# Adapter, row and rank loads moved from the sync queue to the GpSimd queue, with the start-up order of the tensor, scalar and vector engines and the SBUF placement of two small tiles rearranged

A Trainium2 kernel in raw Bass, reviewed for correctness before it was run.

## The reference

~~~python
import numpy as np
import jax
import jax.numpy as jnp
def _softmax(x, axis=-1):
    return jax.nn.softmax(x, axis=axis)
def _gelu(x):
    return jax.nn.gelu(x, approximate=True)
def _silu(x):
    return jax.nn.silu(x)
def _sigmoid(x):
    return jax.nn.sigmoid(x)
def _layernorm(x, axis=-1, eps=1e-05):
    m = jnp.mean(x, axis=axis, keepdims=True)
    v = jnp.var(x, axis=axis, keepdims=True)
    return (x - m) / jnp.sqrt(v + eps)
def _scatter_add(tgt, idx, src, axis=0):
    return tgt.at[idx].add(src)
def _segment_sum(src, seg, n):
    return jax.ops.segment_sum(src, seg, n)
kernel_name = 'mk_cond_resid_d2_seqx_r2_60581c'
def setup_inputs(seed: int=0):
    np.random.seed(seed)
    _w = jnp.asarray
    def _rec_inputs():
        import jax
        import jax.numpy as jnp
        _rk = jax.random.key(seed)
        x = -7.109e-05 + 0.9999 * jax.random.normal(jax.random.fold_in(_rk, 1), (8, 512, 2048), jnp.float32)
        _lenS = 512 - jax.random.randint(jax.random.fold_in(_rk, 7), (8,), 0, max(1, 512 // 4) + 1, jnp.int32)
        _lenS2 = 512 - jax.random.randint(jax.random.fold_in(_rk, 8), (8,), 0, max(1, 512 // 4) + 1, jnp.int32)
        itok_B_4_50 = jax.random.randint(jax.random.fold_in(_rk, 11), (8,), 4, 51, jnp.int32)
        itok_B_0_23 = jax.random.randint(jax.random.fold_in(_rk, 12), (8,), 0, 24, jnp.int32)
        return (x, itok_B_4_50, itok_B_0_23)
    x, itok_B_4_50, itok_B_0_23 = _rec_inputs()
    def _L0_cond_setup():
        import jax, jax.numpy as jnp
        import numpy as np
        RANK = 16
        ALPHA = 16.0
        SCALING = ALPHA / RANK
        key = jax.random.key(seed)
        k1, k2, k3, k4 = jax.random.split(key, 4)
        batch, n_tok, d_in, d_out, n_adapters, rank = (8, 1024, 2048, 2048, 64, RANK)
        x = jax.random.normal(k1, (batch, n_tok, d_in), dtype=jnp.float32)
        A = jax.random.normal(k2, (n_adapters, d_out, rank), dtype=jnp.float32) * 0.02
        B = jax.random.normal(k3, (n_adapters, rank, d_in), dtype=jnp.float32)
        adapter_ids = jax.random.randint(k4, (batch,), 0, n_adapters, dtype=jnp.int32)
        return {'x': x, 'A': A, 'B': B, 'adapter_ids': adapter_ids}
    _L0_cond_all = _L0_cond_setup()
    _L0_cond_in = {k: v for k, v in _L0_cond_all.items() if k in ('A', 'B')}
    del _L0_cond_all
    def _L1_cond_setup():
        import jax, jax.numpy as jnp
        import numpy as np
        R = 16
        ALPHA = 32
        SCALING = ALPHA / R
        SLOTS = 32
        IN_F = 2048
        OUT_F = 2048
        B, T = (8, 512)
        key = jax.random.key(seed)
        k1, k2, k3, k4, k5, k6 = jax.random.split(key, 6)
        x = jax.random.normal(k1, (B, T, IN_F), dtype=jnp.float32)
        adapter_mapping = jax.random.randint(k2, (B,), 0, SLOTS, dtype=jnp.int32)
        W = jax.random.normal(k3, (OUT_F, IN_F), dtype=jnp.float32) * 0.02
        b = jax.random.normal(k4, (OUT_F,), dtype=jnp.float32) * 0.02
        lora_As = jax.random.normal(k5, (SLOTS, IN_F, R), dtype=jnp.float32) * 0.02
        lora_Bs = jax.random.normal(k6, (SLOTS, R, OUT_F), dtype=jnp.float32) * 0.02
        return {'x': x, 'adapter_mapping': adapter_mapping, 'W': W, 'b': b, 'lora_As': lora_As, 'lora_Bs': lora_Bs}
    _L1_cond_all = _L1_cond_setup()
    _L1_cond_in = {k: v for k, v in _L1_cond_all.items() if k in ('W', 'b', 'lora_As', 'lora_Bs')}
    del _L1_cond_all
    return {'x': x, 'itok_B_4_50': itok_B_4_50, 'itok_B_0_23': itok_B_0_23, 'L0_cond_A': _L0_cond_in['A'], 'L0_cond_B': _L0_cond_in['B'], 'L1_cond_W': _L1_cond_in['W'], 'L1_cond_b': _L1_cond_in['b'], 'L1_cond_lora_As': _L1_cond_in['lora_As'], 'L1_cond_lora_Bs': _L1_cond_in['lora_Bs']}
def reference(x, itok_B_4_50, itok_B_0_23, L0_cond_A, L0_cond_B, L1_cond_W, L1_cond_b, L1_cond_lora_As, L1_cond_lora_Bs):
    import jax
    import jax.numpy as jnp
    def _L0_cond_ref(x, A, B, adapter_ids):
        import jax, jax.numpy as jnp
        import numpy as np
        RANK = 16
        ALPHA = 16.0
        SCALING = ALPHA / RANK
        B_req = B[adapter_ids]
        A_req = A[adapter_ids]
        Bx = jnp.einsum('bni,bri->bnr', x, B_req)
        out = jnp.einsum('bnr,bor->bno', Bx, A_req)
        return out * SCALING
    def _L1_cond_ref(x, adapter_mapping, W, b, lora_As, lora_Bs):
        import jax, jax.numpy as jnp
        import numpy as np
        R = 16
        ALPHA = 32
        SCALING = ALPHA / R
        SLOTS = 32
        IN_F = 2048
        OUT_F = 2048
        B, T = (8, 512)
        base_out = jnp.einsum('bti,oi->bto', x, W) + b
        A = lora_As[adapter_mapping]
        Bm = lora_Bs[adapter_mapping]
        lora_h = jnp.einsum('bti,bir->btr', x, A)
        lora_out = jnp.einsum('btr,bro->bto', lora_h, Bm)
        return base_out + lora_out * SCALING
    x = x + _L0_cond_ref(x, L0_cond_A, L0_cond_B, itok_B_4_50)
    x = x + _L1_cond_ref(x, itok_B_0_23, L1_cond_W, L1_cond_b, L1_cond_lora_As, L1_cond_lora_Bs)
    return x
_drawn_inputs = setup_inputs
def setup_inputs(seed=0):
    import zlib
    import numpy as np
    out = dict(_drawn_inputs(seed))
    spreads = {}
    factors = {'L1_cond_b': 8.0}
    for name, (base, spread) in spreads.items():
        noise = np.random.default_rng([zlib.crc32(name.encode()), seed]).standard_normal(out[name].shape)
        drawn = base * np.exp(spread * noise) if base else spread * noise
        out[name] = jnp.asarray(drawn.astype(out[name].dtype))
    for name, factor in factors.items():
        out[name] = (out[name] * factor).astype(out[name].dtype)
    return out
~~~

## The kernel before

This version passed the check below.

~~~python
from contextlib import ExitStack
import concourse.bass as bass
from concourse import mybir
F32 = mybir.dt.float32
F32R = mybir.dt.float32r
I32 = mybir.dt.int32
ALU = mybir.AluOpType
ACT = mybir.ActivationFunctionType
P = 128
NB = 8
T = 512
D = 2048
C = D // P
R = 16
SCALE1 = 32.0 / R
DMA = 16
GROUPS = NB // 2
PRODUCTS = 7
H = C // 2
CH = H // 2
PER_GROUP = PRODUCTS * H
STEPS = GROUPS * PER_GROUP
W_BLOCKS = [((0, 0), (1, 1)), ((0, 0), (0, 1)), ((0, 0), None), ((1, 0), (0, 0)),
            ((0, 1), (1, 1)), ((1, 1), None), ((1, 0), (1, 1))]
W_SIGN = [ALU.add, ALU.add, None, ALU.subtract, ALU.subtract, None, ALU.add]
SUMMED = [0, 1, 3, 4, 6]
STAGED = [0, 1, 2, 5, 6]
STREAMED = [1, 2, 5, 6]
RANKED = [3, 4, 5, 6]
W_ONES, W_TWOS, W_PARTS = 3, 2, 2
X_PARTS = 6
BANKS = 4
X_LOAD_AT = (0, 1, 3, 5)
X_SUM_AT = (2, 4, 5, 6)
X_SPLIT_AT = (2, 4, 7, 7)
IMAGE = 32
def where(s):
    g, rest = divmod(s, PER_GROUP)
    return (g, *divmod(rest, H))
def turn(n):
    return 2 * (n // 2) + 1 - n % 2
def background(s):
    if s >= STEPS:
        return []
    g, i, o = where(s)
    if g:
        places = (0, 2, 4, 5)
        return [IMAGE + 16 * g + 4 * i + places.index(o)] if i < 4 and o in places else []
    if 1 <= s <= 16:
        return [2 * s - 2, 2 * s - 1]
    if 19 <= s <= 22:
        return [IMAGE + 2 * (s - 19), IMAGE + 2 * (s - 19) + 1]
    return [IMAGE + 8 + s - 24] if 24 <= s <= 31 else []
def chunk(z):
    return (None, z) if z < IMAGE else (turn((z - IMAGE) // 8), (z - IMAGE) % 8)
def streamed(z):
    n, k = chunk(z)
    return n is None or (k < 4) == (n % 2 == 1)
STEP_OF = {z: s for s in range(STEPS) for z in background(s)}
STREAM = {z: y for y, z in enumerate(z for z in sorted(STEP_OF) if streamed(z))}
CHUNK_OF_STREAM = {y: z for z, y in STREAM.items()}
FIRST = {STEP_OF[IMAGE + 8 * turn(n)]: n for n in range(NB)}
LAST = {STEP_OF[IMAGE + 8 * turn(n) + 7]: n for n in range(NB)}
IMAGE_LAST = {STEP_OF[8 * j + 7]: j for j in range(4)}
RANK_SPLIT = {(2, 7): 3, (4, 0): 4, (5, 0): 5, (6, 0): 6}
def has_sum(s):
    return 0 <= s < PER_GROUP and where(s)[1] in SUMMED
def sums_before(s):
    return sum(has_sum(t) for t in range(s))
def kept_in_slot(s):
    return sum(has_sum(t) for t in range(s % W_ONES, s + 1, W_ONES))
def rank_number(g, i):
    return len(RANKED) * g + RANKED.index(i)
def staged_number(p, r):
    g, i = divmod(p, PRODUCTS)
    return CH * (len(STAGED) * g + STAGED.index(i)) + r
def loads_in_slot(p, r):
    g, i = divmod(p, PRODUCTS)
    return 2 * (len(STREAMED) * g + STREAMED.index(i)) + r // 2
def last_staged(p, r):
    q = CH * p + r - 2
    while q // CH % PRODUCTS not in STAGED:
        q -= CH
    return q
def build(nc, x, ids0, ids1, a0, a0_down, b0, w, w_rows, bias, a1, b1, mask, w_sums, images, out):
    with ExitStack() as ctx:
        def sb(name, shape, dt, stack=ctx):
            return stack.enter_context(nc.sbuf_tensor(name, shape, dt))
        def bank(name):
            return ctx.enter_context(nc.psum_tensor(name, [P, T], F32))
        def sem(name):
            return ctx.enter_context(nc.semaphore(name))
        resident = [sb(f"resident{k}", [P, H, T], F32) for k in range(2)]
        x_stage = [sb(f"x_stage{k}", [P, 2, T], F32) for k in range(2)]
        w_one = [sb(f"w_one{k}", [P, H, P], F32) for k in range(W_ONES)]
        w_two = [sb(f"w_two{k}", [P, H, P], F32) for k in range(W_TWOS)]
        w_hi = [sb(f"w_hi{k}", [P, H, P], F32R) for k in range(W_PARTS)]
        w_lo = [sb(f"w_lo{k}", [P, H, P], F32R) for k in range(W_PARTS)]
        bg_raw = [sb(f"bg_raw{k}", [P, 2, T], F32) for k in range(2)]
        bg_hi = [sb(f"bg_hi{k}", [P, 2, T], F32R) for k in range(2)]
        bg_lo = [sb(f"bg_lo{k}", [P, 2, T], F32R) for k in range(2)]
        down_raw = [sb(f"down_raw{k}", [P, C, R], F32) for k in range(2)]
        down = sb("down", [P, C, 4, 2, R], F32R)
        bias_sb = sb("bias_sb", [P, C], F32)
        ids_sb = sb("ids_sb", [1, 2, NB], I32)
        sums = [sb(f"sums{k}", [P, H, T], F32) for k in range(2)]
        x_hi = [sb(f"x_hi{k}", [P, 2, T], F32R) for k in range(4)]
        x_lo = [sb(f"x_lo{k}", [P, 2, T], F32R) for k in range(4)]
        with ExitStack() as early:
            a0_raw = sb("a0_raw", [P, NB, C, R], F32, early)
            a1_raw = sb("a1_raw", [P, NB, C, R], F32, early)
            sb("first_tiles", [P, 2, T], F32, early)
            a0_hi = sb("a0_hi", [P, C, NB, R], F32R, early)
            a0_lo = sb("a0_lo", [P, C, NB, R], F32R, early)
            a0_rows = sb("a0_rows", [P, D // 2], F32, early)
            b1_rows = sb("b1_rows", [P, D // 2], F32, early)
            image = sb("image", [P, T], F32, early)
            mask_sb = sb("mask_sb", [P, P], F32, early)
            across = sb("across", [P, P], F32, early)
        for k in (4, 5):
            x_hi.append(sb(f"x_hi{k}", [P, 2, T], F32R))
            x_lo.append(sb(f"x_lo{k}", [P, 2, T], F32R))
        sums.append(sb("sums2", [P, H, T], F32))
        rank_raw = sb("rank_raw", [96, D // 2], F32)
        rank_w = sb("rank_w", [96, D // 2], F32R)
        rank_x = [sb(f"rank_x{k}", [96, T], F32R) for k in range(2)]
        rank_sum = sb("rank_sum", [2 * R, T], F32)
        a1_cols = sums[1][:, CH:H, :].rearrange("p o t -> p (o t)")
        acc = [bank(f"acc{k}") for k in range(BANKS)]
        down_ps = bank("down_ps")
        image_ps = [bank(f"image_ps{k}") for k in range(2)]
        ids_loaded = sem("ids_loaded")
        bias_loaded = sem("bias_loaded")
        adapters_loaded = sem("adapters_loaded")
        mask_loaded = sem("mask_loaded")
        rows_loaded = sem("rows_loaded")
        a1_ready = sem("a1_ready")
        across_done = sem("across_done")
        across_ready = sem("across_ready")
        a0_hi_ready = sem("a0_hi_ready")
        a0_ready = sem("a0_ready")
        image_done = sem("image_done")
        image_ready = sem("image_ready")
        image_stored = sem("image_stored")
        w_one_loaded = [sem(f"w_one_loaded{k}") for k in range(W_ONES)]
        w_two_loaded = [sem(f"w_two_loaded{k}") for k in range(W_TWOS)]
        w_summed = sem("w_summed")
        w_kept = [sem(f"w_kept{k}") for k in range(W_ONES)]
        w_hi_ready = sem("w_hi_ready")
        w_ready = sem("w_ready")
        resident_loaded = [[sem(f"resident_loaded{k}_{r}") for r in range(CH)] for k in range(2)]
        x_loaded = [sem(f"x_loaded{k}") for k in range(2)]
        x_summed = sem("x_summed")
        x_hi_ready = sem("x_hi_ready")
        x_ready = sem("x_ready")
        x_used = sem("x_used")
        step_done = sem("step_done")
        first_added = sem("first_added")
        bank_free = sem("bank_free")
        sum_loaded = [sem(f"sum_loaded{o}") for o in range(H)]
        out_stored = [sem(f"out_stored{o}") for o in range(H)]
        bg_loaded = [sem(f"bg_loaded{k}") for k in range(2)]
        bg_hi_ready = sem("bg_hi_ready")
        bg_ready = sem("bg_ready")
        bg_used = sem("bg_used")
        down_loaded = sem("down_loaded")
        down_hi_ready = sem("down_hi_ready")
        down_ready = sem("down_ready")
        down_copied = sem("down_copied")
        down_added = sem("down_added")
        rank_x_hi_ready = sem("rank_x_hi_ready")
        rank_x_ready = sem("rank_x_ready")
        rank_loaded = sem("rank_loaded")
        rank_hi_ready = sem("rank_hi_ready")
        rank_ready = sem("rank_ready")
        rank_done = sem("rank_done")
        block = ctx.enter_context(nc.Block())
        def f32(ap):
            return ap.bitcast(F32)
        def x_chunk(n, k, r):
            return x[n][:, H * k + 2 * r:H * k + 2 * r + 2, :]
        def x_source(p, r):
            i = p % PRODUCTS
            if i in STAGED:
                return x_stage[r % 2][:, :, :]
            return resident[1 if i == 3 else 0][:, 2 * r:2 * r + 2, :]
        def bg_source(z):
            n, k = chunk(z)
            if streamed(z):
                return bg_raw[STREAM[z] % 2][:, :, :]
            return resident[n % 2][:, 2 * (k % 4):2 * (k % 4) + 2, :]
        def rank_side(i):
            return (0 if i in (5, 6) else 1), (1 if i in (4, 5) else 0)
        @block.sync
        def _(sp):
            def load_w(s):
                g, i, o = where(s)
                one, two = W_BLOCKS[i]
                if s >= W_ONES:
                    sp.wait_ge(w_ready, s - W_ONES + 1)
                    if has_sum(s - W_ONES):
                        sp.wait_ge(w_kept[s % W_ONES], DMA * kept_in_slot(s - W_ONES))
                if g and two:
                    made = s % PER_GROUP
                    sp.wait_ge(w_kept[made % W_ONES], DMA * kept_in_slot(made))
                    source = w_sums[SUMMED.index(i), o]
                else:
                    source = w[H * one[1] + o][:, H * one[0]:H * (one[0] + 1), :]
                sp.dma_start(w_one[s % W_ONES][:, :, :], source).then_inc(w_one_loaded[s % W_ONES], DMA)
                if two and not g:
                    k = sums_before(s)
                    if k >= W_TWOS:
                        sp.wait_ge(w_summed, k - W_TWOS + 1)
                    sp.dma_start(w_two[k % W_TWOS][:, :, :], w[H * two[1] + o][:, H * two[0]:H * (two[0] + 1), :])\
                      .then_inc(w_two_loaded[k % W_TWOS], DMA)
            def keep_sum(s):
                if has_sum(s):
                    sp.wait_ge(w_summed, sums_before(s) + 1)
                    sp.dma_start(w_sums[SUMMED.index(where(s)[1]), where(s)[2]], w_one[s % W_ONES][:, :, :])\
                      .then_inc(w_kept[s % W_ONES], DMA)
            def load_resident(g, k, r):
                if g:
                    sp.wait_ge(x_summed, staged_number(PRODUCTS * (g - 1) + 5 + k, r) + 1)
                sp.dma_start(resident[k][:, 2 * r:2 * r + 2, :], x_chunk(2 * g + k, k, r))\
                  .then_inc(resident_loaded[k][r], DMA)
            def load_x(p, r):
                g, i = divmod(p, PRODUCTS)
                if i not in STREAMED:
                    return
                sp.wait_ge(x_ready, last_staged(p, r) + 1)
                source = x_chunk(2 * g + 1, 0, r) if i < 3 else x_chunk(2 * g, 1, r)
                sp.dma_start(x_stage[r % 2][:, :, :], source).then_inc(x_loaded[r % 2], DMA)
            def load_bg(z):
                if not streamed(z):
                    return
                y = STREAM[z]
                if y >= 2:
                    sp.wait_ge(bg_ready, CHUNK_OF_STREAM[y - 2] + 1)
                n, k = chunk(z)
                source = w_rows[k // 8][:, 2 * (k % 8):2 * (k % 8) + 2, :] if n is None \
                    else x_chunk(n, 1 - n % 2, k % 4)
                sp.dma_start(bg_raw[y % 2][:, :, :], source).then_inc(bg_loaded[y % 2], DMA)
            def load_sum(s):
                g, i, o = where(s)
                if i == 2:
                    if g:
                        sp.wait_ge(out_stored[o], DMA * (4 * g - 1))
                    elif o >= 2:
                        sp.wait_ge(image_done, 4)
                    sp.dma_start(sums[2][:, o, :], x[2 * g + 1][:, o, :]).then_inc(sum_loaded[o], DMA)
                if i == 4:
                    sp.wait_ge(out_stored[o], DMA * (4 * g + 1))
                    sp.dma_start(sums[2][:, o, :], x[2 * g][:, H + o, :]).then_inc(sum_loaded[o], DMA)
            def store(s):
                g, i, o = where(s)
                if i not in RANKED:
                    return
                side, half = rank_side(i)
                k = rank_number(g, i)
                sp.wait_ge(bank_free, s + 1)
                if k:
                    sp.wait_ge(out_stored[o], DMA * k)
                sp.dma_start(out[C * (2 * g + side) + H * half + o], sums[(2, 1, 2, 0)[i - 3]][:, o, :])\
                  .then_inc(out_stored[o], DMA)
            def adapter(layer, n, table):
                a = sp.value_load(ids_sb[0:1, layer, n:n + 1], min_val=0, max_val=table.shape[0] - 1)
                return table[bass.ds(a, 1)]
            def load_down(n):
                if turn(n):
                    sp.wait_ge(down_ready, turn(n))
                sp.dma_start(down_raw[0][:, :, :], adapter(0, n, b0).rearrange("u p c r -> (u p) c r"))\
                  .then_inc(down_loaded, DMA)
                sp.dma_start(down_raw[1][:, :, :], adapter(1, n, a1).rearrange("u p c r -> (u p) c r"))\
                  .then_inc(down_loaded, DMA)
            def load_rank(g, i):
                side, half = rank_side(i)
                n, cols = 2 * g + side, slice(D // 2 * half, D // 2 * (half + 1))
                if rank_number(g, i):
                    sp.wait_ge(rank_ready, rank_number(g, i))
                sp.wait_ge(image_stored, DMA * 4)
                up = adapter(1, n, b1).rearrange("u r d -> (u r) d")[:, cols]
                for row in range(0, 96, 2 * R):
                    sp.dma_start(rank_raw[row:row + R, :], images[R * n:R * (n + 1), cols]).then_inc(rank_loaded, DMA)
                    sp.dma_start(rank_raw[row + R:row + 2 * R, :], up).then_inc(rank_loaded, DMA)
            def load_rows(half):
                if half:
                    sp.wait_ge(image_ready, 2)
                cols = slice(D // 2 * half, D // 2 * (half + 1))
                for n in range(NB):
                    rows = slice(R * n, R * (n + 1))
                    sp.dma_start(a0_rows[rows, :], adapter(0, n, a0).rearrange("u r d -> (u r) d")[:, cols])\
                      .then_inc(rows_loaded, DMA)
                    sp.dma_start(b1_rows[rows, :], adapter(1, n, b1).rearrange("u r d -> (u r) d")[:, cols])\
                      .then_inc(rows_loaded, DMA)
            sp.dma_start(ids_sb[:, 0, :], ids0).then_inc(ids_loaded, DMA)
            sp.dma_start(ids_sb[:, 1, :], ids1).then_inc(ids_loaded, DMA)
            load_w(0)
            for r in range(CH):
                for k in range(2):
                    load_resident(0, k, r)
            load_w(1)
            sp.wait_ge(ids_loaded, 2 * DMA)
            for n in range(NB):
                sp.dma_start(a0_raw[:, n, :, :], adapter(0, n, a0_down).rearrange("u p c r -> (u p) c r"))\
                  .then_inc(adapters_loaded, DMA)
                sp.dma_start(a1_raw[:, n, :, :], adapter(1, n, a1).rearrange("u p c r -> (u p) c r"))\
                  .then_inc(adapters_loaded, DMA)
            sp.dma_start(mask_sb[:, :], mask).then_inc(mask_loaded, DMA)
            for z in background(1):
                load_bg(z)
            load_w(2)
            load_rows(0)
            sp.dma_start(bias_sb[:, :], bias).then_inc(bias_loaded, DMA)
            keep_sum(0)
            for s in range(STEPS):
                g, i, o = where(s)
                p = PRODUCTS * g + i
                keep_sum(s + 1)
                if s + W_ONES < STEPS:
                    load_w(s + W_ONES)
                if o in X_LOAD_AT and p + 1 < PRODUCTS * GROUPS:
                    load_x(p + 1, X_LOAD_AT.index(o))
                if g + 1 < GROUPS and i == 5 and o < CH:
                    load_resident(g + 1, 0, o)
                if g + 1 < GROUPS and i == 6 and o < 2:
                    load_resident(g + 1, 1, 2 * o)
                    load_resident(g + 1, 1, 2 * o + 1)
                if s >= 2:
                    store(s - 2)
                for z in background(s + 2):
                    load_bg(z)
                if s + 2 < STEPS:
                    load_sum(s + 2)
                if s - 2 in IMAGE_LAST:
                    j = IMAGE_LAST[s - 2]
                    sp.wait_ge(image_ready, j + 1)
                    sp.dma_start(images[:, T * j:T * (j + 1)], image[:, :]).then_inc(image_stored, DMA)
                    if j == 1:
                        load_rows(1)
                if s + 4 in FIRST:
                    load_down(FIRST[s + 4])
                if i + 1 in RANKED and o == 3:
                    load_rank(g, i + 1)
            for s in (STEPS - 2, STEPS - 1):
                store(s)
            for o in range(H):
                sp.wait_ge(out_stored[o], DMA * 4 * GROUPS)
        @block.tensor
        def _(pe):
            def multiply_chunk(z):
                pe.wait_ge(bg_ready, z + 1)
                n, k = chunk(z)
                hi, lo = bg_hi[z % 2], bg_lo[z % 2]
                if n is None:
                    j, k = divmod(k, 8)
                    ps = image_ps[j % 2]
                    if k == 0 and j >= 2:
                        pe.wait_ge(image_ready, j - 1)
                    if z == 0:
                        pe.wait_ge(a0_ready, 1)
                    for u in range(2):
                        c = 2 * k + u
                        wa = [t[:, c, :, :].rearrange("p n r -> p (n r)") for t in (a0_hi, a0_lo)]
                        pe.matmul(ps[:, :], wa[0], hi[:, u, :], start=(c == 0), stop=False)
                        pe.matmul(ps[:, :], wa[1], hi[:, u, :], start=False, stop=False)
                        mm = pe.matmul(ps[:, :], wa[0], lo[:, u, :], start=False, stop=False)
                    mm.then_inc(bg_used, 1)
                    if k == 7:
                        pe.wait_ge(across_ready, 1)
                        pe.wait_ge(rows_loaded, 2 * NB * DMA * (j // 2 + 1))
                        pe.matmul(ps[:, :], across[:, :], b1_rows[:, T * (j % 2):T * (j % 2 + 1)],
                                  start=False, stop=True).then_inc(image_done, 1)
                    return
                if k == 0:
                    pe.wait_ge(down_ready, turn(n) + 1)
                    if turn(n):
                        pe.wait_ge(down_added, turn(n))
                for u in range(2):
                    c = 2 * k + u
                    weights = down[:, c, :, :, :].rearrange("p h l r -> p (h l r)")
                    pe.matmul(down_ps[:, :], weights, hi[:, u, :], start=(c == 0), stop=False)
                    mm = pe.matmul(down_ps[:, :], weights, lo[:, u, :], start=False, stop=(c == C - 1))
                mm.then_inc(bg_used, 1)
            def add_rank(s):
                g, i, o = where(s)
                if i not in RANKED:
                    return
                side, half = rank_side(i)
                if o == 0:
                    pe.wait_ge(rank_ready, rank_number(g, i) + 1)
                    pe.wait_ge(rank_x_ready, turn(2 * g + side) + 1)
                if i != 6:
                    pe.wait_ge(first_added, 24 * g + 8 * (i - 3) + o + 1)
                pe.matmul(acc[s % BANKS][:, :], rank_w[:, P * o:P * (o + 1)], rank_x[side][:, :],
                          start=False, stop=True, skip_group_check=True).then_inc(rank_done, 1)
            def step(s):
                g, i, o = where(s)
                p = PRODUCTS * g + i
                ps, ws = acc[s % BANKS], s % W_PARTS
                zs = background(s)
                if s >= BANKS:
                    pe.wait_ge(bank_free, s - BANKS + 1)
                pe.wait_ge(w_ready, s + 1)
                for c in range(H):
                    q = CH * p + c // 2
                    if o == 0 and c % 2 == 0:
                        pe.wait_ge(x_ready, q + 1)
                    hi, lo = x_hi[q % X_PARTS][:, c % 2, :], x_lo[q % X_PARTS][:, c % 2, :]
                    pe.matmul(ps[:, :], w_hi[ws][:, c, :], hi, start=(c == 0), stop=False)
                    pe.matmul(ps[:, :], w_hi[ws][:, c, :], lo, start=False, stop=False)
                    mm = pe.matmul(ps[:, :], w_lo[ws][:, c, :], hi, start=False, stop=(c == H - 1))
                    if o == H - 1 and c in (1, 3):
                        mm.then_inc(x_used, 1)
                    if c == H - 1:
                        mm.then_inc(step_done, 1)
                    if c == 1 and len(zs) > 0:
                        multiply_chunk(zs[0])
                    if c == 3 and s >= 1:
                        add_rank(s - 1)
                    if c == 5 and len(zs) > 1:
                        multiply_chunk(zs[1])
            step(0)
            pe.wait_ge(adapters_loaded, 2 * NB * DMA)
            pe.wait_ge(a1_ready, 1)
            for c in range(C):
                mm = pe.matmul(down_ps[:, 0:P], a1_cols[:, P * c:P * (c + 1)], a0_raw[:, :, c, :], start=(c == 0), stop=(c == C - 1))
            mm.then_inc(across_done, 1)
            for s in range(1, STEPS):
                step(s)
            add_rank(STEPS - 1)
        @block.scalar
        def _(act):
            def split_w(s):
                g, i, o = where(s)
                if has_sum(s):
                    act.wait_ge(w_summed, sums_before(s) + 1)
                else:
                    act.wait_ge(w_one_loaded[s % W_ONES], DMA * (s // W_ONES + 1))
                if s >= W_PARTS:
                    act.wait_ge(step_done, s - W_PARTS + 1)
                act.activation(w_hi[s % W_PARTS][:, :, :], w_one[s % W_ONES][:, :, :], ACT.Copy).then_inc(w_hi_ready, 1)
            def split_x(p, r):
                i, q = p % PRODUCTS, CH * p + r
                if i in STAGED:
                    act.wait_ge(x_summed, staged_number(p, r) + 1)
                else:
                    act.wait_ge(resident_loaded[1 if i == 3 else 0][r], DMA * (p // PRODUCTS + 1))
                if q >= X_PARTS:
                    before, part = divmod(q - X_PARTS, CH)
                    if part < 2:
                        act.wait_ge(x_used, 2 * before + part + 1)
                    else:
                        act.wait_ge(step_done, H * (before + 1))
                if q in (4, 5):
                    act.wait_ge(across_done, 1)
                    act.wait_ge(a0_ready, 1)
                act.activation(x_hi[q % X_PARTS][:, :, :], x_source(p, r), ACT.Copy).then_inc(x_hi_ready, 1)
            def split_bg(z):
                n, k = chunk(z)
                if streamed(z):
                    act.wait_ge(bg_loaded[STREAM[z] % 2], DMA * (STREAM[z] // 2 + 1))
                else:
                    act.wait_ge(resident_loaded[n % 2][k % 4], DMA * (n // 2 + 1))
                if z >= 2:
                    act.wait_ge(bg_used, z - 1)
                act.activation(bg_hi[z % 2][:, :, :], bg_source(z), ACT.Copy).then_inc(bg_hi_ready, 1)
            def split_down(n):
                act.wait_ge(down_loaded, 2 * DMA * (turn(n) + 1))
                if turn(n):
                    act.wait_ge(down_added, turn(n))
                act.activation(down[:, :, 0, 0, :], down_raw[0][:, :, :], ACT.Copy)
                act.activation(down[:, :, 0, 1, :], down_raw[1][:, :, :], ACT.Copy, scale=SCALE1).then_inc(down_hi_ready, 1)
            def copy_down(n):
                act.wait_ge(bg_used, IMAGE + 8 * (turn(n) + 1))
                if turn(n) == 0:
                    act.wait_ge(image_stored, 4 * DMA)
                else:
                    act.wait_ge(rank_x_ready, turn(n))
                act.activation(rank_sum[:, :], down_ps[2 * R:4 * R, :], ACT.Copy).then_inc(down_copied, 1)
            def split_rank_x(n):
                act.wait_ge(down_added, turn(n) + 1)
                if n >= 2:
                    act.wait_ge(rank_done, 32 * (n // 2) - (0 if n % 2 == 0 else 16))
                act.activation(rank_x[n % 2][0:2 * R, :], rank_sum[:, :], ACT.Copy)
                act.activation(rank_x[n % 2][2 * R:4 * R, :], rank_sum[:, :], ACT.Copy).then_inc(rank_x_hi_ready, 1)
            def split_rank(g, i):
                m = rank_number(g, i)
                act.wait_ge(rank_loaded, 6 * DMA * (m + 1))
                if m:
                    act.wait_ge(rank_done, H * m)
                act.activation(rank_w[:, :], rank_raw[:, :], ACT.Copy).then_inc(rank_hi_ready, 1)
            split_w(0)
            for r in range(CH):
                split_x(0, r)
            act.wait_ge(adapters_loaded, 2 * NB * DMA)
            act.activation(a1_cols.rearrange("p (c n r) -> p c n r", c=C, n=NB),
                           a1_raw[:, :, :, :].rearrange("p n c r -> p c n r"), ACT.Copy).then_inc(a1_ready, 1)
            act.activation(a0_hi[:, :, :, :], a0_raw[:, :, :, :].rearrange("p n c r -> p c n r"), ACT.Copy)\
               .then_inc(a0_hi_ready, 1)
            for s in range(STEPS):
                g, i, o = where(s)
                p = PRODUCTS * g + i
                if s + 1 < STEPS:
                    split_w(s + 1)
                if o in X_SPLIT_AT[:2] and p + 1 < PRODUCTS * GROUPS:
                    split_x(p + 1, X_SPLIT_AT.index(o))
                if s - 1 in LAST:
                    copy_down(LAST[s - 1])
                for z in background(s + 1):
                    split_bg(z)
                if s - 1 in LAST:
                    split_rank_x(LAST[s - 1])
                if s + 1 in FIRST:
                    split_down(FIRST[s + 1])
                if (i, o) in RANK_SPLIT:
                    split_rank(g, RANK_SPLIT[i, o])
                if o == X_SPLIT_AT[2] and p + 1 < PRODUCTS * GROUPS:
                    split_x(p + 1, 2)
                    split_x(p + 1, 3)
        @block.vector
        def _(dve):
            def sum_w(s):
                if not has_sum(s):
                    return
                k, one = sums_before(s), w_one[s % W_ONES][:, :, :]
                dve.wait_ge(w_one_loaded[s % W_ONES], DMA * (s // W_ONES + 1))
                dve.wait_ge(w_two_loaded[k % W_TWOS], DMA * (k // W_TWOS + 1))
                dve.tensor_tensor(one, one, w_two[k % W_TWOS][:, :, :], W_SIGN[where(s)[1]]).then_inc(w_summed, 1)
            def split_w(s):
                dve.wait_ge(w_hi_ready, s + 1)
                dve.tensor_tensor(w_lo[s % W_PARTS][:, :, :], w_one[s % W_ONES][:, :, :],
                                  f32(w_hi[s % W_PARTS][:, :, :]), ALU.subtract).then_inc(w_ready, 1)
            def sum_x(p, r):
                g, i = divmod(p, PRODUCTS)
                if i not in STAGED:
                    return
                stage, cs = x_stage[r % 2][:, :, :], slice(2 * r, 2 * r + 2)
                if i == 0:
                    for k in range(2):
                        dve.wait_ge(resident_loaded[k][r], DMA * (g + 1))
                    if CH * p + r >= 2:
                        dve.wait_ge(x_ready, last_staged(p, r) + 1)
                    dve.tensor_tensor(stage, resident[0][:, cs, :], resident[1][:, cs, :], ALU.add).then_inc(x_summed, 1)
                    return
                dve.wait_ge(x_loaded[r % 2], DMA * (loads_in_slot(p, r) + 1))
                dve.tensor_tensor(stage, stage, resident[1 if i in (2, 6) else 0][:, cs, :],
                                  ALU.subtract if i in (1, 6) else ALU.add).then_inc(x_summed, 1)
            def split_x(p, r):
                q = CH * p + r
                dve.wait_ge(x_hi_ready, q + 1)
                dve.tensor_tensor(x_lo[q % X_PARTS][:, :, :], x_source(p, r),
                                  f32(x_hi[q % X_PARTS][:, :, :]), ALU.subtract).then_inc(x_ready, 1)
            def split_bg(z):
                dve.wait_ge(bg_hi_ready, z + 1)
                dve.tensor_tensor(bg_lo[z % 2][:, :, :], bg_source(z), f32(bg_hi[z % 2][:, :, :]), ALU.subtract)\
                   .then_inc(bg_ready, 1)
            def add(s):
                g, i, o = where(s)
                ps = acc[s % BANKS][:, :]
                a0, b1, mid = (t[:, o, :] for t in sums)
                if i != 6:
                    dve.wait_ge(step_done, s + 1)
                if i == 0:
                    if g:
                        dve.wait_ge(out_stored[o], DMA * 4 * g)
                    dve.tensor_tensor(a0, ps, resident[0][:, o, :], ALU.add)
                    dve.tensor_tensor(b1, ps, resident[1][:, o, :], ALU.add).then_inc(bank_free, 1)
                if i == 1:
                    dve.tensor_tensor(b1, b1, ps, ALU.add).then_inc(bank_free, 1)
                if i == 2:
                    dve.wait_ge(sum_loaded[o], DMA * (2 * g + 1))
                    dve.tensor_tensor(mid, mid, ps, ALU.add)
                    dve.tensor_tensor(b1, b1, ps, ALU.subtract).then_inc(bank_free, 1)
                if i == 3:
                    dve.tensor_tensor(a0, a0, ps, ALU.add).then_inc(first_added, 1)
                if i == 4:
                    dve.wait_ge(sum_loaded[o], DMA * (2 * g + 2))
                    dve.tensor_tensor(mid, mid, ps, ALU.add).then_inc(first_added, 1)
                if i == 5:
                    dve.tensor_tensor(a0, a0, ps, ALU.subtract).then_inc(first_added, 1)
            def complete(s):
                g, i, o = where(s)
                if i not in RANKED:
                    return
                tile, f = sums[(2, 1, 2, 0)[i - 3]][:, o, :], H * rank_side(i)[1] + o
                dve.wait_ge(rank_done, H * rank_number(g, i) + o + 1)
                dve.scalar_tensor_tensor(out=tile, in0=acc[s % BANKS][:, :], scalar=bias_sb[:, f:f + 1], in1=tile,
                                         op0=ALU.add, op1=ALU.add).then_inc(bank_free, 1)
            def split_down(n):
                dve.wait_ge(down_hi_ready, turn(n) + 1)
                dve.tensor_tensor(down[:, :, 1, 0, :], down_raw[0][:, :, :], f32(down[:, :, 0, 0, :]), ALU.subtract)
                dve.scalar_tensor_tensor(out=down[:, :, 1, 1, :], in0=down_raw[1][:, :, :], scalar=SCALE1,
                                         in1=f32(down[:, :, 0, 1, :]), op0=ALU.mult, op1=ALU.subtract)\
                   .then_inc(down_ready, 1)
            def add_down(n):
                dve.wait_ge(down_copied, turn(n) + 1)
                dve.tensor_tensor(rank_sum[:, :], down_ps[0:2 * R, :], rank_sum[:, :], ALU.add).then_inc(down_added, 1)
            def split_rank_x(n):
                dve.wait_ge(rank_x_hi_ready, turn(n) + 1)
                dve.tensor_tensor(rank_x[n % 2][4 * R:6 * R, :], rank_sum[:, :], f32(rank_x[n % 2][0:2 * R, :]),
                                  ALU.subtract).then_inc(rank_x_ready, 1)
            def split_rank(g, i):
                dve.wait_ge(rank_hi_ready, rank_number(g, i) + 1)
                lo = rank_w[2 * R:4 * R, :]
                dve.tensor_tensor(lo, rank_raw[2 * R:4 * R, :], f32(lo), ALU.subtract).then_inc(rank_ready, 1)
            sum_w(0)
            sum_x(0, 0)
            split_w(0)
            split_x(0, 0)
            for r in range(1, CH):
                sum_x(0, r)
                split_x(0, r)
            sum_w(1)
            dve.memset(f32(down[:, :, 2:4, :, :]), 0.0)
            dve.wait_ge(a0_hi_ready, 1)
            dve.tensor_tensor(a0_lo[:, :, :, :], a0_raw[:, :, :, :].rearrange("p n c r -> p c n r"),
                              f32(a0_hi[:, :, :, :]), ALU.subtract).then_inc(a0_ready, 1)
            dve.wait_ge(bias_loaded, DMA)
            for s in range(STEPS):
                g, i, o = where(s)
                p = PRODUCTS * g + i
                if s >= 1:
                    add(s - 1)
                if s + 1 < STEPS:
                    split_w(s + 1)
                if p + 1 < PRODUCTS * GROUPS:
                    if o in X_SUM_AT:
                        sum_x(p + 1, X_SUM_AT.index(o))
                    if o in X_SPLIT_AT[:2]:
                        split_x(p + 1, X_SPLIT_AT.index(o))
                if s - 1 in LAST:
                    add_down(LAST[s - 1])
                sum_w(s + 2)
                for z in background(s + 1):
                    split_bg(z)
                if s >= 1:
                    complete(s - 1)
                if s == 1:
                    dve.wait_ge(across_done, 1)
                    dve.wait_ge(mask_loaded, DMA)
                    dve.tensor_tensor(across[:, :], down_ps[:, 0:P], mask_sb[:, :], ALU.mult).then_inc(across_ready, 1)
                if s - 1 in IMAGE_LAST:
                    j = IMAGE_LAST[s - 1]
                    dve.wait_ge(image_done, j + 1)
                    dve.wait_ge(rows_loaded, 2 * NB * DMA * (j // 2 + 1))
                    if j:
                        dve.wait_ge(image_stored, DMA * j)
                    dve.tensor_tensor(image[:, :], image_ps[j % 2][:, :], a0_rows[:, T * (j % 2):T * (j % 2 + 1)],
                                      ALU.add).then_inc(image_ready, 1)
                if s - 1 in LAST:
                    split_rank_x(LAST[s - 1])
                if s + 1 in FIRST:
                    split_down(FIRST[s + 1])
                if (i, o) in RANK_SPLIT:
                    split_rank(g, RANK_SPLIT[i, o])
                if o == X_SPLIT_AT[2] and p + 1 < PRODUCTS * GROUPS:
                    split_x(p + 1, 2)
                    split_x(p + 1, 3)
            add(STEPS - 1)
            complete(STEPS - 1)
def kernel(x, itok_B_4_50, itok_B_0_23, L0_cond_A, L0_cond_B, L1_cond_W, L1_cond_b,
           L1_cond_lora_As, L1_cond_lora_Bs):
    import numpy as np
    import concourse.bacc as bacc
    from concourse.bass_utils import run_bass_kernel_spmd
    def laid(a, shape, order):
        return np.ascontiguousarray(np.asarray(a).reshape(shape).transpose(order))
    n0, n1 = L0_cond_A.shape[0], L1_cond_lora_As.shape[0]
    arrays = {
        "x": laid(x, (NB, T, C, P), (0, 3, 2, 1)),
        "ids0": laid(itok_B_4_50, (1, NB), (0, 1)),
        "ids1": laid(itok_B_0_23, (1, NB), (0, 1)),
        "a0": laid(L0_cond_A, (n0, D, R), (0, 2, 1)),
        "a0_down": laid(L0_cond_A, (n0, C, P, R), (0, 2, 1, 3)),
        "b0": laid(L0_cond_B, (n0, R, C, P), (0, 3, 2, 1)),
        "w": laid(L1_cond_W, (C, P, C, P), (0, 3, 2, 1)),
        "w_rows": laid(L1_cond_W, (D // T, T, C, P), (0, 3, 2, 1)),
        "bias": laid(L1_cond_b, (C, P), (1, 0)),
        "a1": laid(L1_cond_lora_As, (n1, C, P, R), (0, 2, 1, 3)),
        "b1": laid(L1_cond_lora_Bs, (n1, R, D), (0, 1, 2)),
        "mask": np.kron(np.eye(NB), np.full((R, R), SCALE1)).astype(np.float32),
    }
    nc = bacc.Bacc("TRN2", target_bir_lowering=False, num_devices=1, dynamic_dma_scratch_size=1024)
    aps = [nc.dram_tensor(name, a.shape, mybir.dt.from_np(a.dtype), kind="ExternalInput").ap()
           for name, a in arrays.items()]
    w_sums = nc.dram_tensor("w_sums", (len(SUMMED), H, P, H, P), F32, kind="Internal").ap()
    images = nc.dram_tensor("images", (P, D), F32, kind="Internal").ap()
    out = nc.dram_tensor("out", (NB * C, P, T), F32, kind="ExternalOutput").ap()
    build(nc, *aps, w_sums, images, out)
    got = run_bass_kernel_spmd(nc, [arrays], core_ids=[0]).results[0]["out"]
    return np.ascontiguousarray(got.reshape(NB, C, P, T).transpose(0, 3, 1, 2)).reshape(NB, T, D)
~~~

## The change

The sync queue carried the weight and activation stream as well as every id-dependent load, so small gathers delayed the large transfers at start-up. The change gives the id-dependent loads their own issuing engine and splits the adapter semaphore into `a0_loaded` and `a1_loaded`. It also lets the tensor engine run steps 0 and 1 before it needs the adapter cross product. The scalar and vector prologues are reordered so that the first weight, activation and background splits are ready sooner, and `bias_sb` and `ids_sb` move behind the overlaid region.

~~~diff
--- before.py
+++ after.py
@@ -100,10 +100,8 @@
         bg_hi = [sb(f"bg_hi{k}", [P, 2, T], F32R) for k in range(2)]
         bg_lo = [sb(f"bg_lo{k}", [P, 2, T], F32R) for k in range(2)]
         down_raw = [sb(f"down_raw{k}", [P, C, R], F32) for k in range(2)]
         down = sb("down", [P, C, 4, 2, R], F32R)
-        bias_sb = sb("bias_sb", [P, C], F32)
-        ids_sb = sb("ids_sb", [1, 2, NB], I32)
         sums = [sb(f"sums{k}", [P, H, T], F32) for k in range(2)]
         x_hi = [sb(f"x_hi{k}", [P, 2, T], F32R) for k in range(4)]
         x_lo = [sb(f"x_lo{k}", [P, 2, T], F32R) for k in range(4)]
         with ExitStack() as early:
@@ -124,15 +122,19 @@
         rank_raw = sb("rank_raw", [96, D // 2], F32)
         rank_w = sb("rank_w", [96, D // 2], F32R)
         rank_x = [sb(f"rank_x{k}", [96, T], F32R) for k in range(2)]
         rank_sum = sb("rank_sum", [2 * R, T], F32)
+        sb("after_images", [P, T // 2], F32)
+        bias_sb = sb("bias_sb", [P, C], F32)
+        ids_sb = sb("ids_sb", [1, 2, NB], I32)
         a1_cols = sums[1][:, CH:H, :].rearrange("p o t -> p (o t)")
         acc = [bank(f"acc{k}") for k in range(BANKS)]
         down_ps = bank("down_ps")
         image_ps = [bank(f"image_ps{k}") for k in range(2)]
         ids_loaded = sem("ids_loaded")
         bias_loaded = sem("bias_loaded")
-        adapters_loaded = sem("adapters_loaded")
+        a0_loaded = sem("a0_loaded")
+        a1_loaded = sem("a1_loaded")
         mask_loaded = sem("mask_loaded")
         rows_loaded = sem("rows_loaded")
         a1_ready = sem("a1_ready")
         across_done = sem("across_done")
@@ -261,56 +263,17 @@
                 if k:
                     sp.wait_ge(out_stored[o], DMA * k)
                 sp.dma_start(out[C * (2 * g + side) + H * half + o], sums[(2, 1, 2, 0)[i - 3]][:, o, :])\
                   .then_inc(out_stored[o], DMA)
-            def adapter(layer, n, table):
-                a = sp.value_load(ids_sb[0:1, layer, n:n + 1], min_val=0, max_val=table.shape[0] - 1)
-                return table[bass.ds(a, 1)]
-            def load_down(n):
-                if turn(n):
-                    sp.wait_ge(down_ready, turn(n))
-                sp.dma_start(down_raw[0][:, :, :], adapter(0, n, b0).rearrange("u p c r -> (u p) c r"))\
-                  .then_inc(down_loaded, DMA)
-                sp.dma_start(down_raw[1][:, :, :], adapter(1, n, a1).rearrange("u p c r -> (u p) c r"))\
-                  .then_inc(down_loaded, DMA)
-            def load_rank(g, i):
-                side, half = rank_side(i)
-                n, cols = 2 * g + side, slice(D // 2 * half, D // 2 * (half + 1))
-                if rank_number(g, i):
-                    sp.wait_ge(rank_ready, rank_number(g, i))
-                sp.wait_ge(image_stored, DMA * 4)
-                up = adapter(1, n, b1).rearrange("u r d -> (u r) d")[:, cols]
-                for row in range(0, 96, 2 * R):
-                    sp.dma_start(rank_raw[row:row + R, :], images[R * n:R * (n + 1), cols]).then_inc(rank_loaded, DMA)
-                    sp.dma_start(rank_raw[row + R:row + 2 * R, :], up).then_inc(rank_loaded, DMA)
-            def load_rows(half):
-                if half:
-                    sp.wait_ge(image_ready, 2)
-                cols = slice(D // 2 * half, D // 2 * (half + 1))
-                for n in range(NB):
-                    rows = slice(R * n, R * (n + 1))
-                    sp.dma_start(a0_rows[rows, :], adapter(0, n, a0).rearrange("u r d -> (u r) d")[:, cols])\
-                      .then_inc(rows_loaded, DMA)
-                    sp.dma_start(b1_rows[rows, :], adapter(1, n, b1).rearrange("u r d -> (u r) d")[:, cols])\
-                      .then_inc(rows_loaded, DMA)
-            sp.dma_start(ids_sb[:, 0, :], ids0).then_inc(ids_loaded, DMA)
-            sp.dma_start(ids_sb[:, 1, :], ids1).then_inc(ids_loaded, DMA)
             load_w(0)
             for r in range(CH):
                 for k in range(2):
                     load_resident(0, k, r)
             load_w(1)
-            sp.wait_ge(ids_loaded, 2 * DMA)
-            for n in range(NB):
-                sp.dma_start(a0_raw[:, n, :, :], adapter(0, n, a0_down).rearrange("u p c r -> (u p) c r"))\
-                  .then_inc(adapters_loaded, DMA)
-                sp.dma_start(a1_raw[:, n, :, :], adapter(1, n, a1).rearrange("u p c r -> (u p) c r"))\
-                  .then_inc(adapters_loaded, DMA)
-            sp.dma_start(mask_sb[:, :], mask).then_inc(mask_loaded, DMA)
             for z in background(1):
                 load_bg(z)
             load_w(2)
-            load_rows(0)
+            sp.dma_start(mask_sb[:, :], mask).then_inc(mask_loaded, DMA)
             sp.dma_start(bias_sb[:, :], bias).then_inc(bias_loaded, DMA)
             keep_sum(0)
             for s in range(STEPS):
                 g, i, o = where(s)
@@ -334,18 +297,62 @@
                 if s - 2 in IMAGE_LAST:
                     j = IMAGE_LAST[s - 2]
                     sp.wait_ge(image_ready, j + 1)
                     sp.dma_start(images[:, T * j:T * (j + 1)], image[:, :]).then_inc(image_stored, DMA)
-                    if j == 1:
-                        load_rows(1)
+            for s in (STEPS - 2, STEPS - 1):
+                store(s)
+            for o in range(H):
+                sp.wait_ge(out_stored[o], DMA * 4 * GROUPS)
+        @block.gpsimd
+        def _(pool):
+            def adapter(layer, n, table):
+                a = pool.value_load(ids_sb[0:1, layer, n:n + 1], min_val=0, max_val=table.shape[0] - 1)
+                return table[bass.ds(a, 1)]
+            def load_down(n):
+                if turn(n):
+                    pool.wait_ge(down_ready, turn(n))
+                pool.dma_start(down_raw[0][:, :, :], adapter(0, n, b0).rearrange("u p c r -> (u p) c r"))\
+                    .then_inc(down_loaded, DMA)
+                pool.dma_start(down_raw[1][:, :, :], adapter(1, n, a1).rearrange("u p c r -> (u p) c r"))\
+                    .then_inc(down_loaded, DMA)
+            def load_rank(g, i):
+                side, half = rank_side(i)
+                n, cols = 2 * g + side, slice(D // 2 * half, D // 2 * (half + 1))
+                if rank_number(g, i):
+                    pool.wait_ge(rank_ready, rank_number(g, i))
+                pool.wait_ge(image_stored, DMA * 4)
+                up = adapter(1, n, b1).rearrange("u r d -> (u r) d")[:, cols]
+                for row in range(0, 96, 2 * R):
+                    pool.dma_start(rank_raw[row:row + R, :], images[R * n:R * (n + 1), cols])\
+                        .then_inc(rank_loaded, DMA)
+                    pool.dma_start(rank_raw[row + R:row + 2 * R, :], up).then_inc(rank_loaded, DMA)
+            def load_rows(half):
+                if half:
+                    pool.wait_ge(image_ready, 2)
+                cols = slice(D // 2 * half, D // 2 * (half + 1))
+                for n in range(NB):
+                    rows = slice(R * n, R * (n + 1))
+                    pool.dma_start(a0_rows[rows, :], adapter(0, n, a0).rearrange("u r d -> (u r) d")[:, cols])\
+                        .then_inc(rows_loaded, DMA)
+                    pool.dma_start(b1_rows[rows, :], adapter(1, n, b1).rearrange("u r d -> (u r) d")[:, cols])\
+                        .then_inc(rows_loaded, DMA)
+            pool.dma_start(ids_sb[:, 0, :], ids0).then_inc(ids_loaded, DMA)
+            pool.dma_start(ids_sb[:, 1, :], ids1).then_inc(ids_loaded, DMA)
+            pool.wait_ge(ids_loaded, 2 * DMA)
+            for n in range(NB):
+                pool.dma_start(a0_raw[:, n, :, :], adapter(0, n, a0_down).rearrange("u p c r -> (u p) c r"))\
+                    .then_inc(a0_loaded, DMA)
+            for n in range(NB):
+                pool.dma_start(a1_raw[:, n, :, :], adapter(1, n, a1).rearrange("u p c r -> (u p) c r"))\
+                    .then_inc(a1_loaded, DMA)
+            for half in range(2):
+                load_rows(half)
+            for s in range(STEPS):
+                g, i, o = where(s)
                 if s + 4 in FIRST:
                     load_down(FIRST[s + 4])
                 if i + 1 in RANKED and o == 3:
                     load_rank(g, i + 1)
-            for s in (STEPS - 2, STEPS - 1):
-                store(s)
-            for o in range(H):
-                sp.wait_ge(out_stored[o], DMA * 4 * GROUPS)
         @block.tensor
         def _(pe):
             def multiply_chunk(z):
                 pe.wait_ge(bg_ready, z + 1)
@@ -419,14 +426,15 @@
                         add_rank(s - 1)
                     if c == 5 and len(zs) > 1:
                         multiply_chunk(zs[1])
             step(0)
-            pe.wait_ge(adapters_loaded, 2 * NB * DMA)
+            step(1)
+            pe.wait_ge(a0_loaded, NB * DMA)
             pe.wait_ge(a1_ready, 1)
             for c in range(C):
                 mm = pe.matmul(down_ps[:, 0:P], a1_cols[:, P * c:P * (c + 1)], a0_raw[:, :, c, :], start=(c == 0), stop=(c == C - 1))
             mm.then_inc(across_done, 1)
-            for s in range(1, STEPS):
+            for s in range(2, STEPS):
                 step(s)
             add_rank(STEPS - 1)
         @block.scalar
         def _(act):
@@ -491,24 +499,29 @@
                 act.activation(rank_w[:, :], rank_raw[:, :], ACT.Copy).then_inc(rank_hi_ready, 1)
             split_w(0)
             for r in range(CH):
                 split_x(0, r)
-            act.wait_ge(adapters_loaded, 2 * NB * DMA)
+            split_w(1)
+            act.wait_ge(a0_loaded, NB * DMA)
+            act.activation(a0_hi[:, :, :, :], a0_raw[:, :, :, :].rearrange("p n c r -> p c n r"), ACT.Copy)\
+               .then_inc(a0_hi_ready, 1)
+            for z in background(1):
+                split_bg(z)
+            act.wait_ge(a1_loaded, NB * DMA)
             act.activation(a1_cols.rearrange("p (c n r) -> p c n r", c=C, n=NB),
                            a1_raw[:, :, :, :].rearrange("p n c r -> p c n r"), ACT.Copy).then_inc(a1_ready, 1)
-            act.activation(a0_hi[:, :, :, :], a0_raw[:, :, :, :].rearrange("p n c r -> p c n r"), ACT.Copy)\
-               .then_inc(a0_hi_ready, 1)
             for s in range(STEPS):
                 g, i, o = where(s)
                 p = PRODUCTS * g + i
-                if s + 1 < STEPS:
+                if 1 <= s < STEPS - 1:
                     split_w(s + 1)
                 if o in X_SPLIT_AT[:2] and p + 1 < PRODUCTS * GROUPS:
                     split_x(p + 1, X_SPLIT_AT.index(o))
                 if s - 1 in LAST:
                     copy_down(LAST[s - 1])
-                for z in background(s + 1):
-                    split_bg(z)
+                if s:
+                    for z in background(s + 1):
+                        split_bg(z)
                 if s - 1 in LAST:
                     split_rank_x(LAST[s - 1])
                 if s + 1 in FIRST:
                     split_down(FIRST[s + 1])
@@ -582,8 +595,10 @@
                 g, i, o = where(s)
                 if i not in RANKED:
                     return
                 tile, f = sums[(2, 1, 2, 0)[i - 3]][:, o, :], H * rank_side(i)[1] + o
+                if rank_number(g, i) == 0 and o == 0:
+                    dve.wait_ge(bias_loaded, DMA)
                 dve.wait_ge(rank_done, H * rank_number(g, i) + o + 1)
                 dve.scalar_tensor_tensor(out=tile, in0=acc[s % BANKS][:, :], scalar=bias_sb[:, f:f + 1], in1=tile,
                                          op0=ALU.add, op1=ALU.add).then_inc(bank_free, 1)
             def split_down(n):
@@ -605,38 +620,45 @@
                 dve.tensor_tensor(lo, rank_raw[2 * R:4 * R, :], f32(lo), ALU.subtract).then_inc(rank_ready, 1)
             sum_w(0)
             sum_x(0, 0)
             split_w(0)
+            sum_x(0, 1)
             split_x(0, 0)
-            for r in range(1, CH):
-                sum_x(0, r)
-                split_x(0, r)
+            sum_x(0, 2)
+            split_x(0, 1)
+            sum_x(0, 3)
+            split_x(0, 2)
+            split_x(0, 3)
             sum_w(1)
+            split_w(1)
             dve.memset(f32(down[:, :, 2:4, :, :]), 0.0)
             dve.wait_ge(a0_hi_ready, 1)
             dve.tensor_tensor(a0_lo[:, :, :, :], a0_raw[:, :, :, :].rearrange("p n c r -> p c n r"),
                               f32(a0_hi[:, :, :, :]), ALU.subtract).then_inc(a0_ready, 1)
-            dve.wait_ge(bias_loaded, DMA)
+            sum_w(2)
+            for z in background(1):
+                split_bg(z)
             for s in range(STEPS):
                 g, i, o = where(s)
                 p = PRODUCTS * g + i
                 if s >= 1:
                     add(s - 1)
-                if s + 1 < STEPS:
+                if 1 <= s < STEPS - 1:
                     split_w(s + 1)
                 if p + 1 < PRODUCTS * GROUPS:
                     if o in X_SUM_AT:
                         sum_x(p + 1, X_SUM_AT.index(o))
                     if o in X_SPLIT_AT[:2]:
                         split_x(p + 1, X_SPLIT_AT.index(o))
                 if s - 1 in LAST:
                     add_down(LAST[s - 1])
-                sum_w(s + 2)
-                for z in background(s + 1):
-                    split_bg(z)
+                if s:
+                    sum_w(s + 2)
+                    for z in background(s + 1):
+                        split_bg(z)
                 if s >= 1:
                     complete(s - 1)
-                if s == 1:
+                if s == 2:
                     dve.wait_ge(across_done, 1)
                     dve.wait_ge(mask_loaded, DMA)
                     dve.tensor_tensor(across[:, :], down_ps[:, 0:P], mask_sb[:, :], ALU.mult).then_inc(across_ready, 1)
                 if s - 1 in IMAGE_LAST:
~~~

## The check

The check is the build for the chip, then a run in the instruction-level simulator with its race detector on. The run must end, and the outputs must be finite and agree with the reference within bounds. The ways it can end:

A. it passes
B. a data race: two accesses to the same memory (SBUF, PSUM or DRAM) that nothing orders, a PSUM bank conflict among them
C. a semaphore race: a wait that different increments can meet, or an increment or clear that is not ordered with a wait and can change what the wait sees
D. deadlock or hang: instructions wait on each other for ever, whether the build finds the cycle, the simulator stops, or the run times out
E. NaN or inf turns up in an output or on the way
F. wrong values: finite, but they differ from the reference by more than the check allows
G. a read of memory that was never written or still holds another tile's data, or an access out of bounds
H. the build refuses the kernel: no space, an operand or instruction that the hardware rules do not allow, or a check of the builder such as low-precision accumulation
I. the chip stops the program with an error

## The review, before the run

**SBUF overlay.** The `early` tiles take 8192·4 + 4096·3 + 2048 + 512 + 512 = 48128 bytes per partition.
- The later tiles follow the same offsets: `x_hi4` to `x_lo5` end at 16384, `sums2` at 32768, `rank_raw` at 36864, `rank_w` at 40960, `rank_x` at 45056 and `rank_sum` at 47104.
- `after_images` adds 1024 and ends at exactly 48128, covering `mask_sb` and `across`. `bias_sb` and `ids_sb` therefore land on bytes that no early tile uses.
- Peak use is 178176 + 48128 + 128 = 226432, the same as before.

**Overlay guards.**
- `x_hi[4]` waits for `across_done` and `a0_ready`, which cover all readers of `a0_raw`.
- `x_hi[5]` lies on `a1_raw`. Its only reader is the scalar engine's copy into `a1_cols`, which the same wait for `across_done` covers, since the cross product needs `a1_ready`.
- `rank_raw` lies on `a0_lo`. `pool.wait_ge(image_stored, DMA * 4)` puts its load after the last image matmul.
- `a1_cols` lies in `sums[1]` slots 4 to 7. The first vector write there is `add(4)`, which waits for `step_done` 5. The tensor engine reaches that after the cross product.

**Start-up cycle.** `step(1)` now precedes the cross product and contains chunks 0 and 1.
- The chunks need `a0_ready` and `bg_ready` 2.
- The vector prologue supplies these after `a0_hi_ready` and `sum_w(2)`. The scalar engine supplies `a0_hi_ready` after `a0_loaded`, and its `split_bg` calls come before its wait for `a1_loaded`.
- `sum_w(2)` needs `load_w(2)`, which waits only for `w_summed` 1.
- The cross product needs `a1_ready`, still in the scalar prologue. Scalar step 2 waits for `across_done`, which does not depend on that step.
- `across_ready` now comes at vector step 2. Its first use is z = 7, in `step(4)`. No cycle appears.

**Counts moved into the prologue.**
- `split_w` runs for 0 and 1, then `1 <= s < STEPS - 1` gives 2 to the last, on both engines.
- `sum_w` runs for 0, 1 and 2, then from 3. `split_bg` runs for 0 and 1, then from 2. Nothing is repeated or skipped.
- In the interleaved x sums, `sum_x(0, 2)` needs `x_ready` 1 after `split_x(0, 0)`, and `sum_x(0, 3)` needs 2 after `split_x(0, 1)`. Both splits are earlier in program order.

**Semaphores of the new queue.**
- `a0_loaded` and `a1_loaded` each reach 8·16 = 128, and the waits ask for exactly that. `ids_loaded` reaches 32.
- `rows_loaded` reaches 256. The second half is issued only after `image_ready` 2, when every wait for 256 has already passed.
- `down_loaded` grows by 32 per turn, and the next pair waits for `down_ready`. `rank_loaded` grows by 96, and the next six loads wait for `rank_ready`. Neither wait can be met by a later transfer.

**Pool program order.** `load_rows(1)` blocks until vector step 9, and its data is needed at step 12.
- The loop then keeps the old order: down load at s = 15, rank at 19, down at 20, rank at 27, 35 and 43, down at 52 and 68, and rank at 75. Each `down_ready` or `rank_ready` wait names an earlier vector step.
- Loads may now run ahead of sync, but `down_ready`, `rank_ready` and `image_stored` bound them fully.

**Waits removed from sync.** No sync transfer relied on the removed `down_ready` or `rank_ready` waits. Stores, `load_sum`, `load_w` and `load_resident` keep their own waits.

**Other points.** The bias wait moves to the first `complete` with work, s = 24, before any read of `bias_sb`. PSUM use is unchanged: `down_ps` is read after `across_done`, and it is reused from step 19, after `across_ready`. No moved transfer changes dtype: the two id loads are int32 to int32 and the others fp32 to fp32, with unchanged shapes, and the arithmetic is the same.

**Least trusted place.** The build keeps `dynamic_dma_scratch_size=1024`, and software-generated descriptors are now used. The Trainium skill ("DMA: Bandwidth & Descriptors") puts their rings in an SBUF carveout and counts about nine descriptors per engine and side for a 128-partition transfer. At 16 bytes each, a 1024-byte row holds 64, so each transfer fits. Sixteen adapter transfers together need about 144, so they depend on the ring being recycled. No shown line settles how strictly this is checked.

Chances: A 0.82, B 0.04, C 0.02, D 0.04, E 0.01, F 0.01, G 0.01, H 0.04, I 0.01.

Forecast: A

## The result

The version passed the check. It also gave the right result on a Trainium2 chip.

## Why

The change moves work between queues and prologues. It holds because the orderings that matter rest on semaphores or on one engine's program order, not on the old shared position in the sync queue. No run with a part left out is shown, so each slip below is not run.

**The overlaid SBUF bytes.** The `early` tiles take 48128 bytes per partition. The later tiles reach 47104 with `rank_sum`, and `sb("after_images", [P, T // 2], F32)` fills the last 1024. `bias_sb` and `ids_sb` thus start past `across`. Without that filler, `bias_sb` and `ids_sb` would start at 47104, on `mask_sb`. The sync queue's `mask_sb` load and the GpSimd queue's `ids_sb` load would then write the same bytes, unordered.

**Guards on reused bytes.**
- `x_hi[4]` and `x_lo[4]` lie on `a0_raw`. `act.wait_ge(across_done, 1)` and `act.wait_ge(a0_ready, 1)` close its three readers.
- `sums[2]` lies on `first_tiles`, `a0_hi` and half of `a0_lo`. Its slots 0 and 1 cover only the unused `first_tiles`. Slots 2 and up wait `image_done` 4.
- `rank_raw` lies on the other half of `a0_lo`. The moved load kept `pool.wait_ge(image_stored, DMA * 4)`. The GpSimd program has no `store` or `load_sum` calls to slow it, so this wait carries the order; without it the first rank load could reach `a0_lo` too soon.

**The GpSimd stream.** `load_rows(1)` now follows `load_rows(0)` directly, held by `pool.wait_ge(image_ready, 2)`. That value means both image blocks of the first half have been added, so `a0_rows` and `b1_rows` have been read. It also means every wait for 256 on `rows_loaded` has been met before the second 256 increments begin. Without the wait, the second half could overwrite rows still in use, and its increments could meet a wait meant for the first.

**Down and rank loads.** One pair adds 32 to `down_loaded`, and the next pair waits for `down_ready`. Six transfers add 96 to `rank_loaded`, and the next six wait for `rank_ready`.

**Start-up order.** The tensor engine now runs `step(1)` before the cross product, and that step holds chunks 0 and 1. They need `a0_ready` and `bg_ready` 2. The scalar prologue gives `a0_hi_ready` and both background splits before it waits for `a1_loaded`. The vector prologue gives `a0_ready` and both subtractions before its loop. None of these waits on the cross product, so no cycle forms. `across_ready` comes at vector step 2 and is first needed at z = 7 in step 4.

**Interleaved x sums.** `sum_x(0, 2)` waits for `x_ready` 1 and follows `split_x(0, 0)` on the same engine. `sum_x(0, 3)` waits for 2 and follows `split_x(0, 1)`. Had `sum_x(0, 2)` been placed above `split_x(0, 0)`, the vector engine would have waited for an increment that only its own later instruction makes.

**Work lifted out of the loop.** `if 1 <= s < STEPS - 1:` and `if s:` drop exactly the calls that the prologues now make. With the background guard missing on both engines, chunks 0 and 1 would be split twice and `bg_ready` would run two ahead of the data.

**Not settled.** The pass and the chip run show that the build, the simulator and the chip accept the software-generated transfers with `dynamic_dma_scratch_size=1024`. They do not show how near the rings come to full, nor whether the change saves time.

## On a chip

A simulator pass leaves open how the GpSimd queue's software-generated descriptors behave on silicon. The Trainium skill ("SBUF — State Buffer") says their generation stalls while the Vector engine runs a 2-port mode, which bears on time rather than on values. The chip run gave the right result, but no time or ring use is shown.

## The review in hindsight

The forecast was right. The deciding step was the start-up trace: "The chunks need `a0_ready` and `bg_ready` 2", followed back through both prologues to inputs that do not depend on the cross product. The overlay sum to 48128 settled the moved small tiles.

There is one real gap. "Overlay guards" covers `x_hi`, `rank_raw` and `a1_cols`, but leaves out `sums[2]`, whose first two loads have no wait of their own. They are safe only because slots 0 and 1 fall on the unused `first_tiles`, at bytes 16384 to 20480. The tile order and the line `elif o >= 2:` show this. `rank_w`, `rank_x` and `rank_sum`, over `a0_rows`, `b1_rows` and `image`, are not closed by name either.

The place named as least trusted, descriptor space, did no harm in the check or on the chip. The review rightly said that no shown line settled it.

## What to carry to other kernels

When transfers move to another queue, list what the old queue's program order gave for free, and find a semaphore for each item; the new queue may run far ahead. When tiles move around an overlaid region, add up the byte offsets on both sides and check every pair that shares bytes, unguarded first uses included. When calls are lifted from a loop into a prologue, count each call once over the whole run, and check that no engine waits for its own later instruction.
